# A change to a kernel

A Trainium2 kernel in raw Bass. Each change is traced through the code before it is run; then its result is given, and at the end why.

## The inputs

The reference program's inputs, by name, type and shape:

~~~text
x: float32 [4, 1024, 1024]
fside_BxSxS_0: float32 [4, 1024, 1024]
cond_512: float32 [4, 256]
L0_cond_w: float32 [1024]
L0_cond_u: float32 [1024]
L0_ffn_workspace: float32 [16, 1024]
L0_ffn_compete_w: float32 [16, 1024]
L0_ffn_compete_b: float32 [16]
L0_ffn_write_w: float32 [1024, 1024]
L0_ffn_write_b: float32 [1024]
L0_ffn_in_proj_w: float32 [3072, 1024]
L0_ffn_in_proj_b: float32 [3072]
L0_ffn_out_proj_w: float32 [1024, 1024]
L0_ffn_out_proj_b: float32 [1024]
L0_ffn_ig_w: float32 [1, 1024]
L0_ffn_ig_b: float32 [1]
L0_ffn_norm_pre_w: float32 [1024]
L0_ffn_norm_post_w: float32 [1024]
~~~

## The kernel

This version passes the check below. Parts that the changes do not touch are left out, as marked.

~~~python
import concourse.bass as bass
from concourse import mybir
from contextlib import ExitStack
fp32 = mybir.dt.float32
bf16 = mybir.dt.bfloat16
ALU = mybir.AluOpType
ACT = mybir.ActivationFunctionType
AXX = mybir.AxisListType.X
AXXY = mybir.AxisListType.XY
P = 128
B, T, C = 4, 1024, 1024
TD = 256
S, K = 16, 4
H = C // 64
NC = C // P
# ... lines 16 to 18 left out
HP = H // 2
Q = 4
TQ = T // Q
EXP_MAX = 30.0
# ... lines 23 to 26 left out
def wait(eng, sem, count):
    if not (isinstance(count, int) and count <= 0):
        eng.wait_ge(sem, count)
# ... lines 30 to 40 left out
def build(nc, xT, kT, x, cond, w_cols, u_cols, work_t, cw_cols, npre_cols, npost_cols, cb_col, wr_T, wr_b, wq, wk_T,
          wv_T, bq_cols, bk_cols, bv_cols, wo_T, wo_b, npost, out):
    with ExitStack() as ctx:
        def sb(name, shape, dt=fp32):
            return ctx.enter_context(nc.sbuf_tensor(name, shape, dt))
        def sem(name):
            return ctx.enter_context(nc.semaphore(name))
        x0T_d = nc.dram_tensor("x0T_scratch", [NT, P, T], fp32).ap()
        x1T_d = nc.dram_tensor("x1T_scratch", [NT, P, C], fp32).ap()
        sb_d = nc.dram_tensor("score_bias_scratch", [B, HP, 32], fp32).ap()
        xn_d = [nc.dram_tensor(f"x{t}_natural_scratch", [2 * B * T, C // 2], fp32).ap() for t in range(2)]
        rows_in = [sem(f"rows_in_{pr}") for pr in range(2)]
        xn_out = [[[sem(f"x{t}_natural_out_{pr}_{p}") for p in range(2)] for pr in range(2)] for t in range(2)]
        fold_ps, top_ok, idx_ok, sel_ok, e4_ok, w4_ok = (
            sem(v) for v in ("fold_ps", "top", "index", "sel", "e4", "w4"))
        ident = sb("ident", [P, P])
        cwz = sb("cwz", [P, NC, 32])
        sumsq_w = sb("sumsq_w", [P, 32])
        fold = sb("fold", [P, S])
        dup = sb("dup", [P, Q, K * S])
        kmask = sb("kmask", [P, K])
        wmask = sb("wmask", [P, 2, S])
        wsel = [sb(f"wsel_{pr}", [P, 2 * S]) for pr in range(2)]
        tiny = sb("tiny", [P, 4])
        gain = sb("gain", [P, B, NC])
        ucol = sb("ucol", [P, NT])
        wcol = sb("wcol", [P, NT])
        cbcol = sb("cbcol", [P, 1])
        npostc = sb("npostc", [P, NC])
        bqc = sb("bqc", [P, HP])
        bkc = sb("bkc", [P, HP])
        bvc = sb("bvc", [P, HP])
        nprec = sb("nprec", [P, NC])
# ... lines 74 to 83 left out
        def cut1(at, n):
            return cut(24576 + at, n)
# ... lines 86 to 95 left out
        w_in = [[sem(f"weights_in_{i}_{a}") for a in range(8)] for i in range(3)]
# ... lines 97 to 100 left out
            sp.dma_start(weights[v][1][a], weights[v][0][:, a, :]).then_inc(w_in[w_place[v]][a], 16)
        def natural_stored(eng, t, m):
            if m >= 0:
                eng.wait_ge(xn_out[t][m // 16][m % 2], 16 * (m % 16 // 2 + 1))
        banks = [ctx.enter_context(nc.psum_tensor(f"bank{i}", [P, 2 * 512], fp32)) for i in range(4)]
        decay = sb("decay", [P, NT])
# ... lines 107 to 119 stand in the diff
            cond_sems.append(cond_ctx.enter_context(nc.semaphore(name)))
            return cond_sems[-1]
        k_in = [csem("k_in_even"), csem("k_in_odd")]
        r_in = [csem(f"r_in_{i}") for i in range(3)]
        kbuf = [cut1(1024 * i, T) for i in (0, 1)]
# ... lines 125 to 137 stand in the diff
            nc.gpsimd.memset(ident[:], 0.0).then_inc(c_id, 1)
            nc.gpsimd.memset(fold[:], 0.0).then_inc(c_id, 1)
            pool.wait_ge(c_id, 2)
            nc.gpsimd.affine_select(out=ident[:], in_=ident[:], compare_op=ALU.not_equal, fill=1.0, base=0,
                                    pattern=[[-1, P]], channel_multiplier=1).then_inc(c_id, 1)
            for q in range(Q):
                nc.gpsimd.affine_select(out=fold[:], in_=fold[:], compare_op=ALU.not_equal, fill=1.0,
                                        base=-32 * q, pattern=[[-1, S]], channel_multiplier=1).then_inc(c_id, 1)
                pool.wait_ge(c_id, 4 + q)
        def constants_dve(dve):
            n = [0]
            def step(ins):
                n[0] += 1
                ins.then_inc(c_dve, 1)
                dve.wait_ge(c_dve, n[0])
            step(nc.vector.memset(tiny[:, 0:1], -1e-8))
            step(nc.vector.memset(tiny[:, 1:2], 1e-8))
# ... lines 155 to 179 stand in the diff
            nc.vector.tensor_reduce(kmask[:], ident[:].rearrange("p (b k s) -> p k b s", b=2, k=K), AXXY, ALU.add)\
                .then_inc(hc_rows, 1)
            nc.vector.tensor_reduce(wmask[:], ident[:].rearrange("p (b k s) -> p b s k", b=2, k=K), AXX, ALU.add)\
                .then_inc(hc_rows, 1)
            nc.vector.tensor_copy(dup[:].rearrange("p q (k s) -> p q k s", k=K),
                                  ident[:].rearrange("p (q o r) -> p q o r", q=Q, o=1)[:, :, :, 0:S]
                                  .broadcast_to([P, Q, K, S])).then_inc(hc_rows, 1)
            nc.vector.tensor_reduce(sumq[:, 0:32], ident[:].rearrange("p (q r) -> p r q", q=Q), AXX, ALU.add)\
                .then_inc(hc_base, 1)
            dve.wait_ge(hc_base, 2)
            for pr in (1, 0):
                nc.vector.tensor_scalar(base[:, pr:pr + 1], base[:, 0:1], float(T), 2.0 * T * pr + 0.25, ALU.mult,
                                        ALU.add).then_inc(hc_rows, 1)
                dve.wait_ge(hc_rows, 5 - pr)
            nc.vector.tensor_copy(sumq[:, 32:P].rearrange("p (q r) -> p q r", q=Q - 1),
# ... lines 195 to 208 stand in the diff
        eu = [cut1(1024 * i, T) for i in (6, 7)]
        late = [cut1(18944, T), cut1(19968, T)]
        nst = [cut1(20992, T), cut1(22016, T)]
        ekv, euv = cut1(8192, T), [late[0], cut1(9216, T)]
        gfk, gfv = cut1(10240, T), [cut1(11264, T), late[1]]
        den = [cut1(1024 * i, T) for i in (12, 13)]
        x0T = cut1(14336, T)
        diag = [cut1(18432 + P * i, P) for i in (0, 1)]
        lgacc = cut1(17408, B * TQ).rearrange("p (b t) -> p b t", b=B)
# ... lines 218 to 220 left out
        def stage_sem(held, name):
            if name not in held:
                held[name] = sem(name)
            return held[name]
        def fold_logits(done):
            for q in range(Q):
                for b in range(2):
                    last = nc.tensor.matmul(fold_to[64 * b:64 * b + 64, q * TQ:(q + 1) * TQ], dup[:, q, :],
                                            lgacc[:, 2 + b, :], start=True, stop=True, skip_group_check=True)
# ... lines 230 to 233 left out
        def top_index(dve, t, pr, logit):
# ... lines 235 to 237 left out
            nc.vector.scalar_tensor_tensor(top8[:, 16:20], idx8[:, 0:K], base[:, pr:pr + 1], kmask[:], ALU.add, ALU.mult)\
                .then_inc(idx_ok, 1)
            dve.wait_ge(idx_ok, 4 * t + 2 * pr + 1)
            nc.vector.tensor_reduce(gidx[pr][:], top8[:, 16:20], AXX, ALU.max).then_inc(idx_ok, 1)
            nc.vector.tensor_scalar(top8[:, 8:12], top8[:, 0:4], cbcol[:], None, ALU.add).then_inc(sel_ok, 1)
            dve.wait_ge(sel_ok, 4 * t + 2 * pr + 1)
            nc.vector.tensor_scalar(top8[:, 12:13], top8[:, 8:9], -1.0, None, ALU.mult).then_inc(sel_ok, 1)
        def top_exp(act, t, pr):
            act.wait_ge(sel_ok, 4 * t + 2 * pr + 2)
            nc.scalar.activation(top8[:, 8:12], top8[:, 8:12], ACT.Exp, bias=top8[:, 12:13],
                                 accum_out=top8[:, 13:14]).then_inc(e4_ok, 1)
        def top_weights(dve, t, pr):
# ... lines 250 to 253 left out
            nc.vector.scalar_tensor_tensor(top8[:, 16:20], top8[:, 8:12], top8[:, 14:15], kmask[:], ALU.mult, ALU.mult)\
                .then_inc(w4_ok, 1)
            dve.wait_ge(w4_ok, n + 2)
            nc.vector.tensor_reduce(top8[:, 15:16], top8[:, 16:20], AXX, ALU.add).then_inc(w4_ok, 1)
            dve.wait_ge(w4_ok, n + 3)
            nc.vector.tensor_scalar(wsel[pr][:], wmask[:].rearrange("p b s -> p (b s)"), top8[:, 15:16], None, ALU.mult)\
# ... lines 260 to 268 left out
        x0_out = sem("x0_out")
        kc_ok, ek_ok, eu_ok = csem("kc_ok"), csem("ek_ok"), csem("eu_ok")
        er_raw, er_ok, l1_ok = csem("er_raw"), csem("er_ok"), csem("l1_ok")
        dg_ok, ekv_ok, euv_ok = csem("diag_ok"), csem("ekv_ok"), csem("euv_ok")
        prek_ok, prev_ok, gfk_ok, gfv_ok = csem("prek_ok"), csem("prev_ok"), csem("gfk_ok"), csem("gfv_ok")
        sumk_ok, den_ok, guard_ok, l2_ok = csem("sumk_ok"), csem("den_ok"), csem("guard_ok"), csem("l2_ok")
        s_ok, y_ok, euv_used, num_ok = csem("s_ok"), csem("y_ok"), csem("euv_used"), csem("num_ok")
# ... lines 276 to 278 left out
        CH = C // 2
# ... lines 280 to 290 left out
        brows_in = [[sem(f"B_rows_in_{r}_{e}") for e in range(2)] for r in range(2)]
        grp_even, grp_odd, grp_second = (sem(f"B_{v}") for v in ("even", "odd", "second"))
# ... lines 293 to 300 left out
        bias_in = sem("score_bias_in")
        x1T_out = sem("x1T_out")
        obias = lgT
        xTb = [cut(36864 + 1024 * p, 1024).rearrange("p (c t) -> p c t", c=NC) for p in range(2)]
        xT_in = [sem("xT_in_even"), sem("xT_in_odd")]
        xr = [cut(45184 + 1024 * p, C) for p in range(2)]
        xr_in = [sem("xr_in_even"), sem("xr_in_odd")]
        xn_tiles = [v.rearrange("(m p h) c -> m p (h c)", m=NT, h=2) for v in xn_d]
        def load_x(sp, t, b, tc, m, p):
            if t == 0:
                src = x0T_d[b * NC:(b + 1) * NC, :, bass.ds(tc * P, P)].rearrange("c p t -> p c t")
            else:
                src = x1T_d[m, :, :].rearrange("p (c t) -> p c t", c=NC)
            sp.dma_start(xTb[p], src).then_inc(xT_in[p], 16)
# ... lines 315 to 318 left out
        def head(t):
# ... lines 320 to 346 left out
            def sp_write_bias(sp):
                for q in range(Q):
                    sp.dma_start(wbb[32 * q:32 * q + 32, :], wr_b[TQ * q:TQ * q + TQ]
                                 .rearrange("(o c) -> o c", o=1).broadcast_to([32, TQ])).then_inc(c_in, 16)
            def sp_program(sp):
# ... lines 352 to 361 left out
                for g in range(2):
                    sp.dma_start(sb_d[:, 4 * g:4 * g + 4, :].rearrange("b j s -> j b s"),
                                 brows[::32, P * g:P * g + P].rearrange("j (b s) -> j b s", b=B))\
# ... lines 365 to 370 left out
                sp.dma_start(sbias.rearrange("p b x -> p (b x)"),
                             sb_d.rearrange("(o b) h r -> o (b h r)", o=1).broadcast_to([P, B * HS]))\
# ... lines 373 to 378 left out
            def project(pe, ps, xT, name, done, at, to):
                for c in range(at, to):
                    wait_weights(pe, name, c)
                    for q in range(Q):
                        last = nc.tensor.matmul(
                            ps[32 * q:32 * q + 32, :], xT[:, c, :], weights[name][1][c][:, TQ * q:TQ * q + TQ],
                            start=(c == 0), stop=(c == NC - 1), skip_group_check=True)
                    last.then_inc(done, 1)
            def unfold(ps, src, done):
                for j in range(2):
                    last = nc.tensor.transpose(ps[:, j * P:(j + 1) * P], src[:, j * P:(j + 1) * P], ident[:])
                last.then_inc(done, 1)
            def pe_columns(pe, pr):
                pe.wait_ge(w4_ok, 4 * (2 * t + pr) + 4)
                pe.wait_ge(rows_in[pr], 16 * (t + 1))
                for c in range(NC):
                    last = nc.tensor.matmul(psX[pr][:, 32 * c:32 * c + 32], rowsG[pr][:, c * P:(c + 1) * P], wsel[pr][:],
                                            start=True, stop=True, skip_group_check=True)
# ... lines 397 to 401 left out
            def pe_program(pe):
# ... lines 403 to 429 left out
                written(1)
                values(0, 7, NC)
                keys(1)
                values_turned(0)
                values(1, 0, 4)
# ... lines 435 to 440 stand in the diff
                                            kkz[:, hp, :, :], start=True, stop=True, skip_group_check=True)
                last.then_inc(sb_ps, 1)
                values_turned(1)
                pe.wait_ge(vv_ok, 4)
                for hp in range(HP):
# ... lines 446 to 455 left out
                for g, (k, r) in enumerate(groups):
# ... lines 457 to 465 left out
                    for half in range(2):
                        cols = slice(CH * half, CH * half + CH)
                        for j in range(4):
                            for e in range(2):
                                rows = slice(64 * e, 64 * e + 64)
                                last = nc.tensor.matmul(group_bank(g, e)[32 * j:32 * j + 32, cols],
                                                        vvz[rows, 4 * k + j, r, :, :], weights["wo"][1][4 * k + j][rows, cols],
                                                        start=True, stop=True, skip_group_check=True)
# ... lines 474 to 481 left out
            def copy_product(eng, copy, i):
                eng.wait_ge(prod_ps, i + 1)
                copy(Amat[:, :, i, :].rearrange("p b (c r) -> p b c r", c=NC),
                     prod(i)[:, :].rearrange("p (c b r) -> p b c r", c=NC, b=B))\
# ... lines 486 to 495 left out
            def act_columns(act, pr):
                act.wait_ge(xbt_ps, pr + 1)
                nc.scalar.activation(XbT[pr].rearrange("p c x -> p (c x)"), psX[pr], ACT.Copy).then_inc(xbt_ok, 1)
            def act_program(act):
                def norm(pr):
# ... lines 501 to 504 left out
                    nc.scalar.activation(q[:, 1:2], psQ[pr], ACT.Ln, bias=tiny[:, 2:3], scale=1.0 / C)\
                        .then_inc(ln_ok, 1)
                    act.wait_ge(ln_ok, pr + 1)
                    nc.scalar.activation(q[:, 2:3], q[:, 1:2], ACT.Exp, scale=-0.5).then_inc(rs_ok, 1)
                def keys(pr):
                    act.wait_ge(kk_ps, NC * (pr + 1))
                    act.wait_ge(rs_ok, pr + 1)
                    nc.scalar.activation(natk[pr], psK[pr], ACT.Copy, scale=hstat[:, 4 * pr + 2:4 * pr + 3])\
# ... lines 513 to 525 left out
                nc.scalar.activation(kkz.rearrange("p h b s -> p h (b s)"), zeros, ACT.Copy, scale=0.0).then_inc(kz, 1)
# ... lines 527 to 534 left out
                def odd_rows(g):
                    act.wait_ge(grp_ps, g + 1)
                    nc.scalar.activation(Bodd[g], group_bank(g, 1)[:, :], ACT.Copy).then_inc(grp_odd, 1)
                def second_batch(g):
                    k, r = groups[g]
                    act.wait_ge(grp_even, 4 * t + g + 1)
                    nc.scalar.activation(Bmat[k][:, 2 * r + 1, :], Bmat[k][:, 2 * r, :], ACT.Copy).then_inc(grp_second, 1)
# ... lines 542 to 549 left out
            def dve_bias(dve):
# ... lines 551 to 553 left out
                for pr in range(2):
                    nc.vector.tensor_tensor(t1[pr], wbb, ws[:, 0 if t == 0 else pr, :], ALU.add).then_inc(t1_ok, 1)
            def dve_program(dve, logit):
                def written(pr):
                    dve.wait_ge(wr_ps, NC * (pr + 1))
                    dve.wait_ge(t1_ok, pr + 1)
                    nc.vector.tensor_tensor(tsum[pr], psW[pr], t1[pr], ALU.add).then_inc(t2_ok, 1)
                def written_columns(pr):
                    dve.wait_ge(wst_ps, pr + 1)
                    nc.vector.tensor_tensor(wsT[pr].rearrange("p (q j) x -> p j q x", q=Q),
                                            psN[pr].rearrange("p (j q x) -> p j q x", j=2, q=Q),
                                            npostc[:].rearrange("p (q j o) -> p j q o", q=Q, o=1)
                                            .broadcast_to([P, 2, Q, 32]), ALU.mult).then_inc(wsT_ok, 1)
                def workspace(pr):
# ... lines 568 to 570 left out
                    nc.vector.scalar_tensor_tensor(ws[:, pr, :], tsum[pr], hstat[:, 4 * pr + 2:4 * pr + 3], npq,
                                                   ALU.mult, ALU.mult).then_inc(ws_ok, 1)
                def spread(pr, ps, z, bias, have, done):
                    dve.wait_ge(have, pr + 1)
                    for j in range(2):
                        for e in range(2):
# ... lines 577 to 585 left out
                            nc.vector.tensor_tensor(
                                to, have_s,
                                bias[rows, :].rearrange("p (q j o i) -> p j q o i", j=2, o=1, i=1)[:, j, :, :, :]
                                .broadcast_to([64, Q, 2, S]), ALU.add).then_inc(done, 1)
# ... lines 590 to 603 left out
                spread(0, psKT, kkz, bkc, kt_ps, kk_ok)
# ... lines 605 to 607 left out
                spread(0, psVT, vvz, bvc, vt_ps, vv_ok)
                spread(1, psKT, kkz, bkc, kt_ps, kk_ok)
                dve.wait_ge(sb_ps, 1)
                nc.vector.tensor_copy(brows[:, 0:2 * P], psC).then_inc(sb_ok, 1)
                spread(1, psVT, vvz, bvc, vt_ps, vv_ok)
# ... lines 613 to 615 left out
                for g, (k, r) in enumerate(groups):
                    dve.wait_ge(grp_ps, g + 1)
                    if k == 0:
                        nc.vector.tensor_tensor(Bmat[k][:, 2 * r, :], group_bank(g, 0)[:, :], obias[:], ALU.add).then_inc(grp_even, 1)
# ... lines 620 to 626 left out
        def stage1(nexth):
            with nc.Block() as block:
                @block.sync
                def _(sp):
                    def store_natural(n):
                        b, c = n // NC, n % NC
                        wait(sp, nat_ev, n + 1)
                        rows = xn_d[0].rearrange("(b u p h) c -> b h p u c", b=B, u=NC, h=2)
# ... lines 635 to 637 left out
                    for n in range(NT):
                        p = n % 2
                        if n + 2 < NT:
                            wait(sp, ekv_ok, n + 1)
                            wait(sp, euv_ok, n + 1)
                            sp.dma_start(kbuf[p], kT[n + 2, :, :]).then_inc(k_in[p], 16)
                        if n == 3:
                            sp.dma_start(npb, npost.rearrange("(o c) -> o c", o=1).broadcast_to([P, C])).then_inc(hc_in, 16)
                            for q in range(Q):
                                quarter, part = slice(TQ * q, TQ * q + TQ), slice(32 * q, 32 * q + 32)
                                sp.dma_start(npq[part, :], npost[quarter].rearrange("(o c) -> o c", o=1)
                                             .broadcast_to([32, TQ])).then_inc(hc_in, 16)
# ... lines 650 to 652 left out
                        if 18 <= n < 26:
                            q, b = (n - 18) // 2, n % 2
                            wait(sp, lg_ev, 2)
                            for k in range(K):
                                to = 64 * b + S * k
                                sp.dma_start(lgfold[to:to + S, TQ * q:TQ * q + TQ], lgacc[32 * q:32 * q + S, b, :])\
                                    .then_inc(fold_in, 16)
                        if n > 0 and n + 2 < NT:
                            wait(sp, s_ok, n)
                            sp.dma_start(rbuf[(n + 2) % 3], xT[n + 2, :, :]).then_inc(r_in[(n + 2) % 3], 16)
# ... lines 663 to 667 left out
                    wait(sp, ekv_ok, NT - 1)
                    wait(sp, euv_ok, NT - 1)
                    nexth.sp_write_bias(sp)
                    store_natural(NT - 2)
                    wait(sp, x0_ok, NT)
                    sp.dma_start(x0T_d[NT - 1, :, :], x0T).then_inc(x0_out, 16)
                    store_natural(NT - 1)
                    nexth.sp(sp)
                @block.scalar
# ... lines 677 to 682 stand in the diff
                            wait(act, euv_ok, i - 1)
                            wait(act, den_ok, i - 1)
                            nc.scalar.activation(eu[i % 2], kbuf[i % 2], ACT.Exp, bias=ucol[:, i:i + 1])\
                                .then_inc(eu_ok, 1)
                            r = rbuf[i % 3]
                            wait(act, r_in[i % 3], (i // 3 + 1) * 16)
                            nc.scalar.activation(r, r, ACT.Exp, scale=-1.0).then_inc(er_raw, 1)
                        if 0 <= i - 3 < NT:
# ... lines 691 to 693 left out
                            nc.scalar.activation(nst[n % 2], ps_nat[:, :], ACT.Copy).then_inc(nat_ev, 1)
                            if n % NC == NC - 1:
                                wait(act, lg_ok, n + 1)
                                wait(act, lg_ev, n // NC)
                                nc.scalar.activation(rstd, ps_ss, ACT.Ln, bias=tiny[:, 2:3], scale=1.0 / C)\
                                    .then_inc(rln_ok, 1)
                                wait(act, rln_ok, n // NC + 1)
                                nc.scalar.activation(rstd, rstd, ACT.Exp, scale=-0.5).then_inc(rstd_ok, 1)
                        if 0 <= i - 2 < NT:
                            n = i - 2
                            wait(act, s_ok, n + 1)
                            nc.scalar.activation(den[n % 2], den[n % 2], ACT.Exp, scale=-1.0).then_inc(y_ok, 1)
                            if n == NT - 1:
                                top_exp(act, 0, 0)
                        if i < NT:
                            if i > 0:
# ... lines 710 to 720 stand in the diff
                            nc.scalar.activation(r, r, ACT.Ln, bias=1.0).then_inc(l1_ok, 1)
                        if 0 <= i - 2 < NT:
                            n = i - 2
                            wait(act, x0_ok, n + 1)
                            nc.scalar.activation(den[n % 2], x0T, ACT.Square).then_inc(sq_ok, 1)
                        if 0 <= i - 1 < NT:
# ... lines 727 to 735 left out
                def _(dve):
                    constants_dve(dve)
                    def half(dst, src, d, done, x, y):
                        nc.vector.scalar_tensor_tensor(dst[:, x], src[:, y], d, src[:, x], ALU.mult, ALU.add)\
                            .then_inc(done, 1)
                    def forward(v, d2, done):
                        nc.vector.tensor_tensor_scan(v[:, od], d2, v[:, od], 0.0, ALU.mult, ALU.add).then_inc(done, 1)
                    def backward(v, d2, done):
                        back = v[:, ev][:, ::-1]
                        nc.vector.tensor_tensor_scan(back, d2, back, 0.0, ALU.mult, ALU.add).then_inc(done, 1)
                    def logits(b):
                        wait(dve, rstd_ok, b + 1)
                        nc.vector.tensor_tensor(lgacc[:, b, :], ps_lg, rstd, ALU.mult).then_inc(lg_ev, 1)
                    def product(n):
                        wait(dve, eu_ok, n + 1)
                        wait(dve, euv_used, n - 1)
                        nc.vector.scalar_tensor_tensor(euv[n % 2], eu[n % 2], EXP_CAP, kbuf[n % 2], ALU.min, ALU.mult)\
                            .then_inc(euv_ok, 1)
                    for n in range(NT + 1):
                        p = n % 2
                        if n < NT:
                            d = decay[:, n:n + 1]
                            d2 = decay2[:, n:n + 1].broadcast_to([P, HT])
                            g = gfv[p]
# ... lines 760 to 781 stand in the diff
                            wait(dve, s_ok, NT - 1)
                            wait(dve, l1_ok, NT)
                            wait(dve, l2_ok, NT)
                            nc.vector.tensor_tensor(den[(NT - 1) % 2], den[(NT - 1) % 2], rbuf[(NT - 1) % 3], ALU.add)\
                                .then_inc(s_ok, 1)
                        if n > 0:
                            wait(dve, y_ok, n)
                            wait(dve, num_ok, n)
# ... lines 790 to 795 stand in the diff
                        if n < NT:
                            wait(dve, prev_ok, 2 * n + 2)
                            backward(g, d2, gfv_ok)
                            if n > NC and n % NC == 1:
                                logits(n // NC - 1)
                            wait(dve, sumk_ok, n + 1)
                            wait(dve, lg_ok, n - 1)
                            nc.vector.scalar_tensor_tensor(den[p], eu[p], EXP_CAP, ps_den[:, :], ALU.min, ALU.add)\
# ... lines 804 to 806 left out
                    logits(B - 1)
# ... lines 808 to 810 left out
                def _(pool):
                    constants_pool(pool)
                    def cap_k(i, p):
                        wait(pool, k_in[p], (i // 2 + 1) * 16)
                        wait(pool, prek_ok, 2 * (i - 1))
                        wait(pool, ekv_ok, i - 1)
                        nc.gpsimd.tensor_scalar(ek[p], kbuf[p], EXP_MAX, None, ALU.min).then_inc(kc_ok, 1)
                    def cap_r(i, p):
                        r = rbuf[i % 3]
                        wait(pool, er_raw, i + 1)
                        nc.gpsimd.tensor_scalar(r, r, ER_CAP, None, ALU.min).then_inc(er_ok, 1)
                    def product_k(i, p):
# ... lines 823 to 829 stand in the diff
                    for i in range(1, NT + 1):
                        p = i % 2
                        if 1 < i < NT:
                            cap_k(i, p)
                        if i > 1:
                            n = i - 2
# ... lines 836 to 838 left out
                            nc.gpsimd.tensor_tensor(den[n % 2], den[n % 2], rbuf[n % 3], ALU.add).then_inc(s_ok, 1)
# ... lines 840 to 843 left out
                    nexth.pool(pool, cond_sems)
                @block.tensor
                def _(pe):
                    pe.wait_ge(c_id, 7)
                    def add(ps, w, v, at, start):
# ... lines 849 to 855 stand in the diff
                                         start=True, stop=True)
                    for n in range(NT + 1):
                        p = n % 2
                        if n > 0:
                            g = gfv[1 - p]
                            wait(pe, gfv_ok, 2 * n)
                            add(ps_num, ident[:], g[:, ev], 0, False)
                            add(ps_num, ident[:], g[:, od], HT, False)
                            add(ps_num, diag[1 - p], g[:, HT:T - 1], 1, False)
                            add(ps_num, diag[1 - p], g[:, 1:HT], HT, False).then_inc(num_ok, 1)
                        if n < NT:
# ... lines 867 to 869 left out
                            add(ps_den, ident[:], gfk[:, ev], 0, True)
                            add(ps_den, ident[:], gfk[:, od], HT, True)
                            add(ps_den, diag[p], gfk[:, HT:T - 1], 1, False)
                            add(ps_den, diag[p], gfk[:, 1:HT], HT, False).then_inc(sumk_ok, 1)
                        if n > 0:
                            wait(pe, x0_ok, n)
                            wait(pe, nat_ev, n - 1)
                            for tc in range(NC):
                                last = nc.tensor.transpose(ps_nat[:, tc * P:(tc + 1) * P], x0T[:, tc * P:(tc + 1) * P],
                                                           ident[:])
                            last.then_inc(nat_ok, 1)
                        if n < NT:
                            wait(pe, euv_ok, n + 1)
                            wait(pe, x0_ok, n)
                            add(ps_num, ident[:], euv[p][:, ev], 0, True)
                            add(ps_num, ident[:], euv[p][:, od], HT, True).then_inc(euv_used, 1)
# ... lines 886 to 891 stand in the diff
                                for q in range(Q):
                                    last = nc.tensor.matmul(ps[32 * q:32 * q + 32, :], w, v[:, q * TQ:(q + 1) * TQ],
                                                            start=(c == 0 and ps is ps_lg), stop=(c == NC - 1),
                                                            skip_group_check=True)
                            last.then_inc(lg_ok, 1)
                    nexth.pe_columns(pe, 0)
                    pe.wait_ge(lg_ev, B)
# ... lines 899 to 913 left out
        def tail(t, nexth):
# ... lines 915 to 953 left out
            with nc.Block() as block:
                @block.sync
                def _(sp):
                    def store(m, p):
# ... lines 958 to 965 left out
                        elif isinstance(m, int) and m == NT - 1:
                            for h in range(2):
                                half = slice(CH * h, CH * h + CH)
                                sp.wait_ge(last_fin, h + 2)
                                sp.dma_start(out[m, :, half], x1s[p][:, half]).then_inc(x1_out[p], 16)
# ... lines 971 to 980 left out
                    def step(b, tc, m, p):
                        if not (isinstance(m, int) and m < 2):
                            wait(sp, sc_ps, m - 1)
                            load_x(sp, t, b, tc, m, p)
                        if exists(m - 4):
                            store(m - 4, p)
                        if exists(m - 2):
                            load_residual(m - 2, p)
                        if isinstance(m, int) and 2 <= m < 8:
                            send_rows(sp, t, *((0, 0), (1, 0), (2, 1), (3, 1), (2, 0), (3, 0))[m - 2])
                        if first and m == 8:
                            for r in range(2):
                                for e in range(2):
                                    sp.wait_ge(brows_in[r][e], 8 * 16)
                        if first and 8 <= m < 28:
                            send_weights(sp, *early[m - 8])
                        if first and 24 <= m < 28:
                            send_weights(sp, *early[m - 4])
                        if first and m == 25:
                            nexth.sp_write_bias(sp)
# ... lines 1001 to 1027 left out
                def _(pe):
# ... lines 1029 to 1038 left out
                    def body(m, p):
# ... lines 1040 to 1056 left out
                        if exists(m):
# ... lines 1058 to 1066 left out
                            if not first and isinstance(m, int) and m == NT - 1:
                                for h in range(2):
                                    cols = slice(512 * h, 512 * h + 512)
                                    for k in range(2):
                                        last = nc.tensor.matmul(ps_o[:, cols], attT[:, k * P:(k + 1) * P],
                                                                Bmat[k][:, i, cols], start=(k == 0), stop=(k == 1),
                                                                skip_group_check=True)
                                    last.then_inc(last_o, 1)
                            else:
                                for k in range(2):
                                    for h in range(2):
                                        cols = slice(512 * h, 512 * h + 512)
                                        last = nc.tensor.matmul(ps_o[:, cols], attT[:, k * P:(k + 1) * P],
                                                                Bmat[k][:, i, cols], start=(k == 0), stop=(k == 1),
                                                                skip_group_check=True)
# ... lines 1082 to 1088 left out
                    def logits_turned(m):
# ... lines 1090 to 1092 left out
                        nc.tensor.transpose(turned_to(m), lognat[tc].rearrange("p b k s -> p (b k s)"),
                                            ident[:]).then_inc(lt_ps, 1)
# ... lines 1095 to 1133 left out
                def _(dve):
                    def submax(m, p):
# ... lines 1136 to 1142 left out
                        nc.vector.tensor_reduce(mxp, s3, AXX, ALU.max).then_inc(mx_ok, 1)
# ... lines 1144 to 1147 left out
                    def logits_natural(m, p):
                        if first and exists(m - 3):
# ... lines 1150 to 1155 left out
                            nc.vector.tensor_scalar(lognat[n % NC][:, n // NC % 2, :, :],
                                                    ps_l2.rearrange("p (k s) -> p k s", k=K),
                                                    stat2[1 - p][:, 2:3], None, ALU.mult).then_inc(l_ok, 1)
                    def residual(m, p):
                        if exists(m - 1):
# ... lines 1161 to 1164 left out
                            nc.vector.tensor_tensor(y, ps_o[:, :], xr[1 - p], ALU.add).then_inc(y_ok, 1)
                    def body(m, p):
                        if exists(m):
                            e3 = sc[p].rearrange("p (h s) -> p h s", h=H)
                            wait(dve, e_ok, m + 1)
                            nc.vector.tensor_reduce(den16[:], e3, AXX, ALU.add).then_inc(sum_ok, 1)
# ... lines 1171 to 1174 left out
                            nc.vector.tensor_tensor(att.rearrange("p (h s) -> p h s", h=H), e3,
                                                    rcp.rearrange("p (h o) -> p h o", o=1)
                                                    .broadcast_to([P, H, S]), ALU.mult).then_inc(att_ok, 1)
# ... lines 1178 to 1195 left out
                        if exists(m - 1):
                            if not first and isinstance(m, int) and m == NT - 1:
                                dve.wait_ge(y_ok, NT - 1)
                                wait(dve, x1_out[0], (NT - 2) // 2 * 16)
                                nc.vector.tensor_tensor(x1s[0], y, npb, ALU.mult).then_inc(last_z, 1)
# ... lines 1201 to 1224 left out
                    def last_rows(z):
                        dve.wait_ge(rows_last, 32)
                        for h in range(2):
                            half = slice(CH * h, CH * h + CH)
# ... lines 1229 to 1241 left out
                        for h in range(2):
                            half = slice(CH * h, CH * h + CH)
                            nc.vector.scalar_tensor_tensor(z[:, half], z[:, half], stat[:, 2:3], xo_last[:, half],
                                                           ALU.mult, ALU.add).then_inc(last_fin, 1)
# ... lines 1246 to 1253 left out
                def _(act):
                    nc.scalar.preload_act_table_set("natural_log_exp_and_others")
                    def expo(m, p):
                        wait(act, sub_ok, m + 1)
                        nc.scalar.activation(sc[p], sc[p], ACT.Exp, scale=SCALE).then_inc(e_ok, 1)
                    def att_rows(m):
                        wait(act, at_ps, m + 1)
                        wait(act, o_ps, m)
                        nc.scalar.activation(attT, ps_at, ACT.Copy).then_inc(at_ev, 1)
                    def logit_columns(m):
# ... lines 1264 to 1267 left out
                        nc.scalar.activation(lgT[:, tc * P:(tc + 1) * P], turned_to(m), ACT.Copy).then_inc(lt_ev, 1)
                    def norm(m):
# ... lines 1270 to 1272 left out
                        nc.scalar.activation(stat[:, 1:2], stat[:, 0:1], ACT.Ln, bias=tiny[:, 2:3],
                                             scale=1.0 / C).then_inc(ln_ok, 1)
                        wait(act, ln_ok, m + 1)
                        nc.scalar.activation(stat[:, 2:3], stat[:, 1:2], ACT.Exp, scale=-0.5).then_inc(rs_ok, 1)
                    def logit_parts(m):
                        wait(act, l_ps, m + 1)
                        nc.scalar.activation(lp, ps_l, ACT.Copy).then_inc(lp_ok, 1)
# ... lines 1280 to 1283 left out
                    def next_norm(m, p):
                        q = stat2[p]
                        wait(act, ssq2_ok, m + 1)
                        nc.scalar.activation(q[:, 1:2], q[:, 0:1], ACT.Ln, bias=tiny[:, 2:3],
                                             scale=1.0 / C).then_inc(ln2_ok, 1)
                        wait(act, ln2_ok, m + 1)
                        nc.scalar.activation(q[:, 2:3], q[:, 1:2], ACT.Exp, scale=-0.5).then_inc(rs2_ok, 1)
                    def columns(m):
                        wait(act, xt_ps, m + 1)
                        if m < NT - 1:
                            wait(act, l_ps, m)
                            wait(act, x1T_out, m * 16)
                            nc.scalar.activation(x1T, ps_x[:, :], ACT.Copy).then_inc(xt_ev, 1)
                        else:
                            nc.scalar.activation(y[:, 0:CH], ps_x[:, 0:CH], ACT.Copy).then_inc(xt_ev, 1)
# ... lines 1299 to 1332 left out
                    else:
                        for h in range(2):
                            half = slice(CH * h, CH * h + CH)
# ... lines 1336 to 1338 left out
                            if h == 0:
                                act.wait_ge(last_sq, 1)
                                nc.scalar.activation(stat[:, 4:5], stat[:, 0:1], ACT.Identity, bias=tiny[:, 2:3],
                                                     scale=1.0 / C).then_inc(last_eps, 1)
                        act.wait_ge(last_sq, 2)
                        act.wait_ge(last_eps, 1)
                        nc.scalar.activation(stat[:, 3:4], stat[:, 1:2], ACT.Ln, bias=stat[:, 4:5],
                                             scale=1.0 / C).then_inc(ln_ok, 1)
                        wait(act, ln_ok, NT)
                        nc.scalar.activation(stat[:, 2:3], stat[:, 3:4], ACT.Exp, scale=-0.5).then_inc(rs_ok, 1)
# ... lines 1349 to 1356 left out
                else:
                    @block.gpsimd
                    def _(pool):
                        def body(m, p):
# ... lines 1361 to 1364 left out
                            nc.gpsimd.tensor_tensor(x1s[p], x1s[p], xo[p], ALU.add).then_inc(fin, 1)
# ... lines 1366 to 1371 left out
def kernel(**inputs):
# ... lines 1373 to 1383 left out
    arrays = {
# ... lines 1385 to 1394 left out
        "cb_col": np.tile(i["L0_ffn_compete_b"], 2 * B).reshape(P, 1),
# ... lines 1396 to 1417 left out
~~~

## The check

Each version is built for the chip and then run in the instruction-level simulator with its race detector on. The run must end, and the outputs must be finite and agree with the reference within bounds. A version can fail by a data race, a semaphore race, a deadlock, NaN or inf, wrong values, a read of memory that it has not written, or a refusal by the build. The simulator fills memory that was never written with NaN and refuses most reads of bytes that still belong to an earlier tile. The race detector takes semaphore waits and drains, with what follows from them, as order. Queue order serves between TensorE's matmuls and transposes, except in the row-tile case below; on another engine it does not order a compute instruction's write after an earlier compute instruction's read, whatever the distance. It also counts as data races, when nothing orders them, two engines on one PSUM bank and 32-partition quadrant, reads included; two matmuls from different row tiles of one tiling mode into one bank and quadrant; and two Pool instructions in which different Q7 cores both read or both write the same 16 partitions, the cores being counted from each operand's start partition. A wait on an engine's compute instruction covers its earlier compute instructions. Most reads of SBUF or PSUM bytes last written under another tensor's name are refused, padding included.

## Change 1, to the kernel above

~~~diff
--- before.py
+++ after.py
@@ -107,13 +107,15 @@
         decay2 = banks[3][:, 512:512 + NT]
         small = banks[3][:, 512 + NT:512 + NT + 32]
         decay_ps = banks[3][:, 512 + NT + 32:512 + 2 * NT + 32]
-        cin = sem("const_in")
+        cin, decay_in, cols_in = sem("logit_cols_in"), sem("decay_in"), sem("head_cols_in")
+        cond_ps, c_lw = sem("cond_ps"), sem("logit_weights")
         c_id = sem("const_ident")
         c_dve = sem("const_dve")
         c_act = sem("const_act")
         hc_base, hc_rows, hc_in = (sem(f"head_const_{v}") for v in ("base", "rows", "in"))
-        condb = cut1(16384, B * TD)
-        cwraw = cut1(18432, NC * S)
+        ones, bmask, cond_of = cut1(16384, P), cut1(16512, B), cut1(16516, B)
+        condp, cond_part = cut1(16520, B * TD // P), cut1(16536, 1)
+        cwraw = cut1(14336, NC * S)
         cond_sems = []
         cond_ctx = ExitStack()
         def csem(name):
@@ -125,13 +127,16 @@
         rbuf = [cut1(1024 * i, T) for i in (2, 3, 15)]
         def constants_sp(sp):
             sp.dma_start(kbuf[0], kT[0, :, :]).then_inc(k_in[0], 16)
-            sp.dma_start(condb.rearrange("p (b d) -> p b d", b=B),
-                         cond.rearrange("(o b) d -> o b d", o=1).broadcast_to([P, B, TD])).then_inc(cin, 16)
-            for dst, src in ((wcol[:], w_cols), (ucol[:], u_cols), (cwraw, cw_cols), (nprec[:], npre_cols), (npostc[:], npost_cols),
-                             (cbcol[:], cb_col), (bqc[:], bq_cols), (bkc[:], bk_cols), (bvc[:], bv_cols)):
+            sp.dma_start(condp, cond.rearrange("b (j e) -> (b j) e", j=P // B)).then_inc(decay_in, 16)
+            sp.dma_start(wcol[:], w_cols).then_inc(decay_in, 16)
+            sp.dma_start(ucol[:], u_cols).then_inc(cin, 16)
+            sp.dma_start(kbuf[1], kT[1, :, :]).then_inc(k_in[1], 16)
+            sp.dma_start(rbuf[0], xT[0, :, :]).then_inc(r_in[0], 16)
+            for dst, src in ((cwraw, cw_cols), (nprec[:], npre_cols)):
                 sp.dma_start(dst, src).then_inc(cin, 16)
-            sp.dma_start(rbuf[0], xT[0, :, :]).then_inc(r_in[0], 16)
-            sp.dma_start(kbuf[1], kT[1, :, :]).then_inc(k_in[1], 16)
+            for dst, src in ((npostc[:], npost_cols), (cbcol[:], cb_col), (bqc[:], bq_cols), (bkc[:], bk_cols),
+                             (bvc[:], bv_cols)):
+                sp.dma_start(dst, src).then_inc(cols_in, 16)
             for n in (1, 2):
                 sp.dma_start(rbuf[n], xT[n, :, :]).then_inc(r_in[n], 16)
         def constants_pool(pool):
@@ -155,25 +160,26 @@
             step(nc.vector.memset(tiny[:, 2:4], 1e-6))
             step(nc.vector.memset(cwz[:], 0.0))
             step(nc.vector.memset(sumsq_w[:], 1.0))
+            step(nc.vector.memset(ones, 1.0))
+            dve.wait_ge(c_id, 3)
+            step(nc.vector.tensor_reduce(bmask, ident[:].rearrange("p (b j) -> p b j", b=B), AXX, ALU.add))
             head_constants_dve(dve)
-            dve.wait_ge(cin, 10 * 16)
-            step(nc.vector.tensor_reduce(small[:, 0:4], condb.rearrange("p (b d) -> p b d", b=B), AXX, ALU.add))
-            step(nc.vector.tensor_tensor(cwz[:, :, 0:S], cwraw.rearrange("p (c s) -> p c s", c=NC),
-                                         nprec[:].rearrange("p (c o) -> p c o", o=1).broadcast_to([P, NC, S]),
-                                         ALU.mult))
+            dve.wait_ge(decay_in, 2 * 16)
+            step(nc.vector.tensor_reduce(cond_part, condp, AXX, ALU.add))
+            step(nc.vector.tensor_scalar(cond_of, bmask, cond_part, None, ALU.mult))
+            dve.wait_ge(k_in[0], 16)
+            nc.vector.tensor_scalar(ek[0], kbuf[0], EXP_MAX, None, ALU.min).then_inc(kc_ok, 1)
             dve.wait_ge(c_act, 3)
             step(nc.vector.tensor_scalar(small[:, 8:12], small[:, 4:8], 1.0, None, ALU.add))
             step(nc.vector.reciprocal(small[:, 12:16], small[:, 8:12]))
             step(nc.vector.tensor_scalar(small[:, 16:20], small[:, 12:16], 0.5, 0.5, ALU.mult, ALU.add))
             step(nc.vector.tensor_scalar(small[:, 20:24], small[:, 12:16], 0.2, 0.8, ALU.mult, ALU.add))
             half = small[:, 16:20].rearrange("p (b o) -> p b o", o=1).broadcast_to([P, B, NC])
-            g4 = small[:, 20:24].rearrange("p (b o) -> p b o", o=1).broadcast_to([P, B, NC])
             step(nc.vector.tensor_tensor(decay[:].rearrange("p (b c) -> p b c", b=B),
                                          wcol[:].rearrange("p (b c) -> p b c", b=B), half, ALU.mult))
             step(nc.vector.tensor_tensor(decay_ps.rearrange("p (b c) -> p b c", b=B),
                                          wcol[:].rearrange("p (b c) -> p b c", b=B), half, ALU.mult))
             step(nc.vector.tensor_tensor(decay2, decay[:], decay_ps, ALU.mult))
-            step(nc.vector.tensor_copy(gain[:], g4))
         def head_constants_dve(dve):
             dve.wait_ge(c_id, 3)
             nc.vector.tensor_reduce(base[:, 0:1], ident[:, 64:P], AXX, ALU.add).then_inc(hc_base, 1)
@@ -195,14 +201,22 @@
                                   sumq[:, 0:32].rearrange("p (o r) -> p o r", o=1).broadcast_to([P, Q - 1, 32]))\
                 .then_inc(hc_rows, 1)
         def constants_act(act):
-            act.wait_ge(cin, 10 * 16)
+            act.wait_ge(decay_in, 2 * 16)
             nc.scalar.activation(wcol[:], wcol[:], ACT.Exp).then_inc(c_act, 1)
             act.wait_ge(c_act, 1)
             nc.scalar.activation(wcol[:], wcol[:], ACT.Exp, scale=-1.0).then_inc(c_act, 1)
+            act.wait_ge(cond_ps, 1)
+            nc.scalar.activation(small[:, 4:8], small[:, 0:4], ACT.Exp, scale=-1.0).then_inc(c_act, 1)
             act.wait_ge(kc_ok, 1)
             nc.scalar.activation(ek[0], ek[0], ACT.Exp).then_inc(ek_ok, 1)
-            act.wait_ge(c_dve, 6)
-            nc.scalar.activation(small[:, 4:8], small[:, 0:4], ACT.Exp, scale=-1.0).then_inc(c_act, 1)
+        def gain_act(act):
+            nc.scalar.activation(gain[:], small[:, 20:24].rearrange("p (b o) -> p b o", o=1).broadcast_to([P, B, NC]),
+                                 ACT.Copy).then_inc(c_lw, 1)
+        def logit_weights_act(act):
+            act.wait_ge(cin, 3 * 16)
+            for c in range(NC):
+                nc.scalar.activation(cwz[:, c, 0:S], cwraw[:, S * c:S * c + S], ACT.Copy, scale=nprec[:, c:c + 1])\
+                    .then_inc(c_lw, 1)
         HT = T // 2
         ev, od = slice(0, HT), slice(HT, T)
         ek = [cut1(1024 * i, T) for i in (4, 5)]
@@ -435,6 +449,8 @@
                 keys_turned(1)
                 values(1, 4, NC)
                 pe.wait_ge(kk_ok, 8)
+                if t == 0:
+                    pe.wait_ge(cols_in, 5 * 16)
                 for hp in range(HP):
                     r0 = 32 * (hp % 4)
                     last = nc.tensor.matmul(psC[r0:r0 + 1, hp // 4 * P:(hp // 4 + 1) * P], bqc[:, hp:hp + 1],
@@ -677,6 +693,7 @@
                 def _(act):
                     nc.scalar.preload_act_table_set("natural_log_exp_and_others")
                     constants_act(act)
+                    act.wait_ge(cin, 16)
                     for i in range(NT + 3):
                         if i < NT:
                             wait(act, k_in[i % 2], (i // 2 + 1) * 16)
@@ -710,11 +727,15 @@
                                 wait(act, kc_ok, i + 1)
                                 nc.scalar.activation(ek[i % 2], ek[i % 2], ACT.Exp).then_inc(ek_ok, 1)
                             else:
-                                act.wait_ge(c_dve, 12)
+                                act.wait_ge(c_dve, 14)
                                 act.wait_ge(c_id, 3)
                             wait(act, num_ok, i - 1)
                             nc.scalar.activation(diag[i % 2], ident[:], ACT.Copy, scale=decay[:, i:i + 1])\
                                 .then_inc(dg_ok, 1)
+                            if i == 0:
+                                gain_act(act)
+                            if i == 1:
+                                logit_weights_act(act)
                         if 0 <= i - 1 < NT:
                             r = rbuf[(i - 1) % 3]
                             wait(act, er_ok, i)
@@ -760,22 +781,28 @@
                             wait(dve, ek_ok, n + 1)
                             wait(dve, sumk_ok, n)
                             half(gfk, ek[p], d, prek_ok, od, ev)
-                            wait(dve, ekv_ok, n + 1)
-                            wait(dve, num_ok, n - 1)
-                            half(g, ekv, d, prev_ok, od, ev)
+                            if n > 0:
+                                wait(dve, ekv_ok, n + 1)
+                                wait(dve, num_ok, n - 1)
+                                half(g, ekv, d, prev_ok, od, ev)
                             half(gfk, ek[p], d, prek_ok, ev, od)
-                            half(g, ekv, d, prev_ok, ev, od)
-                            if n == 0:
-                                product(0)
+                            if n > 0:
+                                half(g, ekv, d, prev_ok, ev, od)
                             wait(dve, prek_ok, 2 * n + 1)
                             forward(gfk, d2, gfk_ok)
                             wait(dve, prek_ok, 2 * n + 2)
                             backward(gfk, d2, gfk_ok)
+                            if n == 0:
+                                product(0)
+                                wait(dve, ekv_ok, 1)
+                                half(g, ekv, d, prev_ok, od, ev)
+                                half(g, ekv, d, prev_ok, ev, od)
                             wait(dve, prev_ok, 2 * n + 1)
                             forward(g, d2, gfv_ok)
                         if n + 1 < NT:
                             product(n + 1)
                         if n == NT:
+                            dve.wait_ge(cols_in, 5 * 16)
                             dve.wait_ge(fold_in, 32 * 16)
                             top_rows(dve, 0, 0, lgfold)
                             top_index(dve, 0, 0, lgfold)
@@ -790,6 +817,8 @@
                             wait(dve, x0_out, (n - 1) * 16)
                             wait(dve, lg_ok, n - 1)
                             wait(dve, nat_ok, n - 1)
+                            if n == 1:
+                                dve.wait_ge(c_lw, 1)
                             scale = gain[:].rearrange("p b c -> p (b c)")[:, n - 1:n]
                             nc.vector.scalar_tensor_tensor(x0T, ps_num[:, :], scale, den[1 - p], ALU.mult, ALU.mult)\
                                 .then_inc(x0_ok, 1)
@@ -823,7 +852,6 @@
                         wait(pool, ek_ok, i + 1)
                         wait(pool, prev_ok, 2 * i)
                         nc.gpsimd.tensor_tensor(ekv, ek[p], kbuf[p], ALU.mult).then_inc(ekv_ok, 1)
-                    cap_k(0, 0)
                     product_k(0, 0)
                     cap_k(1, 1)
                     cap_r(0, 0)
@@ -849,7 +877,9 @@
                         n = v.shape[-1]
                         return nc.tensor.matmul(ps[:, at:at + n], w, v, start=start, stop=not start,
                                                 skip_group_check=True)
-                    pe.wait_ge(c_dve, 7)
+                    pe.wait_ge(c_dve, 9)
+                    nc.tensor.matmul(small[:, 0:4], ones, cond_of, start=True, stop=True, skip_group_check=True)\
+                        .then_inc(cond_ps, 1)
                     for _ in range(6):
                         nc.tensor.matmul(ps_nat[:, 0:512], ident[:],
                                          ident[:].rearrange("p (o i) -> p o i", o=1).broadcast_to([P, 4, P]),
@@ -886,6 +916,8 @@
                         if n > 0:
                             c = (n - 1) % NC
                             wait(pe, sq_ok, n)
+                            if n == 1:
+                                pe.wait_ge(c_lw, NC + 1)
                             if c == 0:
                                 wait(pe, lg_ev, (n - 1) // NC)
                             for ps, w, v in ((ps_lg, cwz[:, c, :], x0T), (ps_ss, sumsq_w[:], den[1 - p])):
~~~

### Trace

1. Hunks in order.
   - Setup: `cin` now covers fewer loads; `decay_in`, `cols_in`, `cond_ps`, `c_lw` are new; `condb` becomes `ones`, `bmask`, `cond_of`, `condp`, `cond_part` at 16384 to 16537; `cwraw` moves to 14336.
   - `constants_sp`: loads are reordered over `decay_in` (2), `cin` (3: `ucol`, `cwraw`, `nprec`) and `cols_in` (5).
   - `constants_dve`: adds `ones`, `bmask`, `cond_part`, `cond_of` and the first cap of `ek[0]`; drops `cwz` and `gain`.
   - `constants_act`, `gain_act`, `logit_weights_act`: the conditioning sum comes from PSUM; gain and `cwz` are made on ACT.
   - Head PE: `cols_in` 80 before `bqc`.
   - ACT loop: `cin` 16 before it, `c_dve` 14, the two helpers at `i` 0 and 1.
   - DVE loop: the `n == 0` order of `ekv` work, a `cols_in` wait, `c_lw` 1 at `n == 1`.
   - Pool: `cap_k(0, 0)` removed.
   - PE: `c_dve` 9, a matmul into `small[:, 0:4]`, and `c_lw` 9 before the logits.

2. Arena offsets. `rbuf` at 15 ends at 16384. `ones` takes 16384 to 16512, `bmask` to 16516, `cond_of` to 16520, `condp` (4*256/128 = 8) to 16528, `cond_part` 16536. `lgacc` starts at 17408. All lie inside the old `condb` range, and none overlap each other. `cwraw`, 128 words from 14336, lies under `x0T`. Does `x0T` overwrite it too early? The first `x0T` write, at `n == 1`, waits `y_ok` 1, which ACT raises at `i = 2`, after `logit_weights_act` at `i = 1`. That order is safe.

3. `c_dve` count. Five steps precede (three on `tiny`, then `cwz`, `sumsq_w`); `ones` is 6, `bmask` 7, `cond_part` 8, `cond_of` 9. PE waiting for 9 is right, and it also covers `sumsq_w`. Then add 10, reciprocal 11, `small[16:20]` 12, `small[20:24]` 13, `decay` 14, `decay_ps` 15, `decay2` 16. ACT at 14 has `decay` and the gain source.

4. Conditioning arithmetic. `condp` puts 32 partitions to each batch with 8 values each. `bmask` sums `ident` over 32-column groups, so it marks the batch of a partition. Ones transposed times `cond_of` gives each batch's sum on all partitions, as the old reduce did. The operands are fp32 in SBUF and the output is 4 columns of PSUM, which is legal. `cond_ps` orders ACT's read.

5. Deadlock at the start. DVE reaches `c_act` 3 after its own `kc_ok`; ACT gives `c_act` 3 after `cond_ps`, which needs `c_dve` 9, given earlier. PE also needs `c_id` 7, which comes from Pool alone. Pool's `product_k(0, 0)` needs `ek_ok` 1, which needs DVE's `kc_ok`. No cycle is visible.

6. `kc_ok` now has two incrementers. Can Pool's increment from `cap_k(1, 1)` meet ACT's wait for 1? Pool first passes `ek_ok` 1 in `product_k`, and ACT raises that only after its `kc_ok` 1 wait. The two increments are ordered.

7. ACT's new `act.wait_ge(cin, 16)`. Which increments can bring `cin` to 16? SP issues `ucol`, then `kbuf[1]`, `rbuf[0]`, `cwraw`, `nprec`, with no wait between. Three of these add 16 to `cin`, a total of 48. The Trainium skill's DMA page says completion is not FIFO per issuing engine, and that two DMAs in flight on one semaphore let a later one's increments fill an earlier one's count. Does anything hold `cwraw` back until `ucol` lands? Nothing in `constants_sp` does. So `cwraw` or `nprec` can satisfy the 16 while `ucol` is in flight.

8. Could another wait of ACT make step 7 harmless? Earlier ACT waits are `decay_in` 32, `cond_ps`, `kc_ok` 1, and none depends on `ucol`. The next reader is `bias=ucol[:, i:i + 1]` at `i = 0`. The full `cin` 48 comes only at `i = 1`. The wait is ambiguous, and the read of `ucol` behind it is unordered with its load. Elsewhere the printed code gives loads in flight together separate semaphores (`r_in` has three, `w_in` one per piece) or waits for the total. The old `cin` wait was for its total, 160.

9. `cols_in`: both waits are for 5*16, its total, so no ambiguity. `decay_in` at 32 is likewise the total of two loads.

10. `gain_act`. Its source `small[:, 20:24]` lies in `banks[3]` from column 512, the same 2 KiB PSUM bank as `decay_ps` and `decay2`. ACT is released by `c_dve` 14, while DVE goes on to steps 15 and 16, writing `decay_ps` and `decay2` there, then reads `d2` in the `n == 0` scans. Does DVE wait for ACT's read? `c_lw` 1 is waited only at `n == 1`. `ek_ok` 1 and `eu_ok` 1 precede `gain_act` on ACT. So ACT reading and DVE writing one bank in all quadrants are unordered: a PSUM bank conflict as well.

11. `cwz` and `c_lw`. Gain gives 1, eight activations reach 9, and PE waits `NC + 1` = 9. All come from ACT in order. ACT's writes to `cwz` follow the DVE memset, by `c_dve` 14. DVE's `c_lw` 1 can only be met by the gain, since it is the first on a strict FIFO engine.

12. DVE at `n == 0`. `product(0)` moves after the `gfk` scans and before `ekv` is used. `ekv_ok` 1 comes from Pool without needing it. The halves give `prev_ok` 1 and 2, as later waits expect. ACT's wait on `euv_ok` is `i - 1`, so `i = 1` needs none. No hang appears.

13. Weighing. Two faults stand: the `cin` 16 wait over three unordered loads, and the bank conflict from `gain_act`. ACT reaches the `cin` wait before its loop, ahead of `gain_act` at the end of `i = 0`, and the ambiguity does not depend on timing. The forecast is a semaphore race first, with the PSUM conflict the close second.

Verdict before the run: it fails with a semaphore race (chance of passing: 4 in 100).

### Result

The version failed with a semaphore race.

~~~text
SemaphoreRace: Activation (I-494) waits for semaphore $140 logit_cols_in >= 16, which can be met by SP (I-55) (incremented it to 16) and also by SP (I-59) (incremented it to 48): on hardware the wait may pass after either.
~~~

## Trying a fix

Step 7's fault: I-494 is ACT's `act.wait_ge(cin, 16)`; I-55 and I-59, reaching 16 and 48, fit `ucol` and `nprec`, the first and third `cin` loads. Moving `ucol` to `decay_in` gives whole-total waits. Step 10's bank conflict needs order in both directions too.

~~~diff
--- before.py
+++ after.py
@@ -130,5 +130,5 @@
             sp.dma_start(condp, cond.rearrange("b (j e) -> (b j) e", j=P // B)).then_inc(decay_in, 16)
             sp.dma_start(wcol[:], w_cols).then_inc(decay_in, 16)
-            sp.dma_start(ucol[:], u_cols).then_inc(cin, 16)
+            sp.dma_start(ucol[:], u_cols).then_inc(decay_in, 16)
             sp.dma_start(kbuf[1], kT[1, :, :]).then_inc(k_in[1], 16)
             sp.dma_start(rbuf[0], xT[0, :, :]).then_inc(r_in[0], 16)
@@ -165,5 +165,5 @@
             step(nc.vector.tensor_reduce(bmask, ident[:].rearrange("p (b j) -> p b j", b=B), AXX, ALU.add))
             head_constants_dve(dve)
-            dve.wait_ge(decay_in, 2 * 16)
+            dve.wait_ge(decay_in, 3 * 16)
             step(nc.vector.tensor_reduce(cond_part, condp, AXX, ALU.add))
             step(nc.vector.tensor_scalar(cond_of, bmask, cond_part, None, ALU.mult))
@@ -202,5 +202,5 @@
                 .then_inc(hc_rows, 1)
         def constants_act(act):
-            act.wait_ge(decay_in, 2 * 16)
+            act.wait_ge(decay_in, 3 * 16)
             nc.scalar.activation(wcol[:], wcol[:], ACT.Exp).then_inc(c_act, 1)
             act.wait_ge(c_act, 1)
@@ -214,5 +214,5 @@
                                  ACT.Copy).then_inc(c_lw, 1)
         def logit_weights_act(act):
-            act.wait_ge(cin, 3 * 16)
+            act.wait_ge(cin, 2 * 16)
             for c in range(NC):
                 nc.scalar.activation(cwz[:, c, 0:S], cwraw[:, S * c:S * c + S], ACT.Copy, scale=nprec[:, c:c + 1])\
@@ -694,5 +694,4 @@
                     nc.scalar.preload_act_table_set("natural_log_exp_and_others")
                     constants_act(act)
-                    act.wait_ge(cin, 16)
                     for i in range(NT + 3):
                         if i < NT:
@@ -728,5 +727,5 @@
                                 nc.scalar.activation(ek[i % 2], ek[i % 2], ACT.Exp).then_inc(ek_ok, 1)
                             else:
-                                act.wait_ge(c_dve, 14)
+                                act.wait_ge(c_dve, 16)
                                 act.wait_ge(c_id, 3)
                             wait(act, num_ok, i - 1)
@@ -790,4 +789,6 @@
                                 half(g, ekv, d, prev_ok, ev, od)
                             wait(dve, prek_ok, 2 * n + 1)
+                            if n == 0:
+                                dve.wait_ge(c_lw, 1)
                             forward(gfk, d2, gfk_ok)
                             wait(dve, prek_ok, 2 * n + 2)
@@ -818,6 +819,4 @@
                             wait(dve, lg_ok, n - 1)
                             wait(dve, nat_ok, n - 1)
-                            if n == 1:
-                                dve.wait_ge(c_lw, 1)
                             scale = gain[:].rearrange("p b c -> p (b c)")[:, n - 1:n]
                             nc.vector.scalar_tensor_tensor(x0T, ps_num[:, :], scale, den[1 - p], ALU.mult, ALU.mult)\
~~~

`decay_in` now counts three loads and both its waits ask for 48; `cin` counts two and its wait asks for 32. `c_dve` 16 puts `gain_act` after DVE's last constant write, and `c_lw` 1 puts it before the first scan reads `decay2`. ACT reaches the gain at `i = 0` without needing that scan, so no cycle appears. The residual risk is a fault in left-out lines that use the moved arena or PSUM ranges. Chance of passing: 82 in 100.

The patched version passed the check.

The run confirms that whole-total waits on `decay_in` and `cin` close the reported race; the patched version was not run on a chip. The patch cures the fault. The conditioning sum now also waits for `ucol`, which it never reads, and `gain_act` loses its overlap with the last two constant steps and the first scan. The bank edits were not tested alone, so the run does not prove that they were needed.

## Why change 1 failed

The deciding rule is that a wait for part of a semaphore's total does not say which of the loads in flight has landed. The Trainium skill's DMA page gives its ground: completion is not FIFO per issuing engine. Before the change, both `cin` waits asked for `10 * 16`, the total of ten loads.

A chip could be harmed too: `bias=ucol[:, i:i + 1]` at `i = 0` could read `ucol` before its load lands (not run on a chip).

The trace in hindsight. The forecast was right, and by the right cause; step 7 decided it.

Step 8 is false in one list: "Earlier ACT waits are `decay_in` 32, `cond_ps`, `kc_ok` 1". `act.wait_ge(c_act, 1)` also stands in `constants_act`; it waits for an ACT Exp and says nothing of `ucol`, so the conclusion holds.

Step 10's second fault is not in the run's message. From the printed lines it stands: after `c_dve` 14, ACT reads `small[:, 20:24]` while DVE may write `decay_ps` and `decay2` in the same bank.

To carry over. When a change splits a group of DMA loads over several semaphores, check for every wait that each increment it does not count is ordered after the wait or after the increments that it counts. For loads in flight together, that takes a wait for their full total or a semaphore for each.
